# RNN and LSTM pipeline: on-chip re-slicing by VectorE in place of DMAs, two-slot buffers, and a schedule loop unrolled by two

A Trainium2 kernel in raw Bass, reviewed for correctness before it was run.

## The reference

~~~python
import numpy as np
import jax
import jax.numpy as jnp
def _softmax(x, axis=-1):
    return jax.nn.softmax(x, axis=axis)
def _gelu(x):
    return jax.nn.gelu(x, approximate=True)
def _silu(x):
    return jax.nn.silu(x)
def _sigmoid(x):
    return jax.nn.sigmoid(x)
def _layernorm(x, axis=-1, eps=1e-05):
    m = jnp.mean(x, axis=axis, keepdims=True)
    v = jnp.var(x, axis=axis, keepdims=True)
    return (x - m) / jnp.sqrt(v + eps)
def _scatter_add(tgt, idx, src, axis=0):
    return tgt.at[idx].add(src)
def _segment_sum(src, seg, n):
    return jax.ops.segment_sum(src, seg, n)
kernel_name = 'mk_cond_resid_d2_seqx_r2_a05498'
def setup_inputs(seed: int=0):
    np.random.seed(seed)
    _w = jnp.asarray
    def _rec_inputs():
        import jax
        import jax.numpy as jnp
        _rk = jax.random.key(seed)
        x = -0.000125 + 0.9999 * jax.random.normal(jax.random.fold_in(_rk, 1), (32, 128, 512), jnp.float32)
        _lenS = 128 - jax.random.randint(jax.random.fold_in(_rk, 7), (32,), 0, max(1, 128 // 4) + 1, jnp.int32)
        _lenS2 = 128 - jax.random.randint(jax.random.fold_in(_rk, 8), (32,), 0, max(1, 128 // 4) + 1, jnp.int32)
        cond_1024 = -0.00493535 + 1.00056 * jax.random.normal(jax.random.fold_in(_rk, 11), (32, 512), jnp.float32)
        return (x, cond_1024)
    x, cond_1024 = _rec_inputs()
    def _L0_cond_setup():
        import jax, jax.numpy as jnp
        import numpy as np
        N, T, D, H = (64, 256, 512, 512)
        key = jax.random.key(seed)
        k1, k2, k3, k4 = jax.random.split(key, 4)
        x = jax.random.normal(k1, (N, T, D), dtype=jnp.float32)
        h0 = jax.random.normal(k2, (N, H), dtype=jnp.float32)
        Wx = jax.random.normal(k3, (D, H), dtype=jnp.float32) / np.sqrt(D)
        Wh = jax.random.normal(k4, (H, H), dtype=jnp.float32) / np.sqrt(H)
        b = jnp.zeros((H,), dtype=jnp.float32)
        return {'x': x, 'h0': h0, 'Wx': Wx, 'Wh': Wh, 'b': b}
    _L0_cond_all = _L0_cond_setup()
    _L0_cond_in = {k: v for k, v in _L0_cond_all.items() if k in ('Wx', 'Wh', 'b')}
    del _L0_cond_all
    def _L1_cond_setup():
        import jax, jax.numpy as jnp
        import numpy as np
        import math
        N, T, D, H = (64, 256, 512, 512)
        key = jax.random.key(seed)
        k1, k2, k3, k4 = jax.random.split(key, 4)
        x = jax.random.normal(k1, (N, T, D), dtype=jnp.float32)
        h0 = jax.random.normal(k2, (N, H), dtype=jnp.float32)
        Wx = jax.random.normal(k3, (D, 4 * H), dtype=jnp.float32) / math.sqrt(D)
        Wh = jax.random.normal(k4, (H, 4 * H), dtype=jnp.float32) / math.sqrt(H)
        b = jnp.zeros((4 * H,), dtype=jnp.float32)
        return {'x': x, 'h0': h0, 'Wx': Wx, 'Wh': Wh, 'b': b}
    _L1_cond_all = _L1_cond_setup()
    _L1_cond_in = {k: v for k, v in _L1_cond_all.items() if k in ('Wx', 'Wh', 'b')}
    del _L1_cond_all
    return {'x': x, 'cond_1024': cond_1024, 'L0_cond_Wx': _L0_cond_in['Wx'], 'L0_cond_Wh': _L0_cond_in['Wh'], 'L0_cond_b': _L0_cond_in['b'], 'L1_cond_Wx': _L1_cond_in['Wx'], 'L1_cond_Wh': _L1_cond_in['Wh'], 'L1_cond_b': _L1_cond_in['b']}
def reference(x, cond_1024, L0_cond_Wx, L0_cond_Wh, L0_cond_b, L1_cond_Wx, L1_cond_Wh, L1_cond_b):
    import jax
    import jax.numpy as jnp
    def _L0_cond_ref(x, h0, Wx, Wh, b):
        import jax, jax.numpy as jnp
        import numpy as np
        N, T, D, H = (64, 256, 512, 512)
        xW = jnp.einsum('ntd,dh->nth', x, Wx) + b
        xW_t = jnp.swapaxes(xW, 0, 1)
        def step(prev_h, xw):
            next_h = jnp.tanh(prev_h @ Wh + xw)
            return (next_h, next_h)
        _, h_t = jax.lax.scan(step, h0, xW_t)
        return jnp.swapaxes(h_t, 0, 1)
    def _L1_cond_ref(x, h0, Wx, Wh, b):
        import jax, jax.numpy as jnp
        import numpy as np
        import math
        N, T, D, H = (64, 256, 512, 512)
        Hdim = h0.shape[1]
        xW = jnp.einsum('ntd,dg->ntg', x, Wx) + b
        def step(carry, xw_t):
            prev_h, prev_c = carry
            a = xw_t + prev_h @ Wh
            i = jax.nn.sigmoid(a[:, :Hdim])
            f = jax.nn.sigmoid(a[:, Hdim:2 * Hdim])
            o = jax.nn.sigmoid(a[:, 2 * Hdim:3 * Hdim])
            g = jnp.tanh(a[:, 3 * Hdim:])
            next_c = f * prev_c + i * g
            next_h = o * jnp.tanh(next_c)
            return ((next_h, next_c), next_h)
        c0 = jnp.zeros_like(h0)
        _, hs = jax.lax.scan(step, (h0, c0), jnp.swapaxes(xW, 0, 1))
        return jnp.swapaxes(hs, 0, 1)
    x = x + _L0_cond_ref(x, cond_1024, L0_cond_Wx, L0_cond_Wh, L0_cond_b)
    x = x + _L1_cond_ref(x, cond_1024, L1_cond_Wx, L1_cond_Wh, L1_cond_b)
    return x
_drawn_inputs = setup_inputs
def setup_inputs(seed=0):
    import zlib
    import numpy as np
    out = dict(_drawn_inputs(seed))
    spreads = {'L0_cond_b': (0.0, 0.1), 'L1_cond_b': (0.0, 0.295)}
    factors = {}
    for name, (base, spread) in spreads.items():
        noise = np.random.default_rng([zlib.crc32(name.encode()), seed]).standard_normal(out[name].shape)
        drawn = base * np.exp(spread * noise) if base else spread * noise
        out[name] = jnp.asarray(drawn.astype(out[name].dtype))
    for name, factor in factors.items():
        out[name] = (out[name] * factor).astype(out[name].dtype)
    return out
~~~

## The kernel before

This version passed the check below.

~~~python
from contextlib import ExitStack
import concourse.bass as bass
from concourse import mybir
ALU = mybir.AluOpType
ACT = mybir.ActivationFunctionType
F32 = mybir.dt.float32
F32R = mybir.dt.float32r
P = 128
TG = 4
STAGES = 5
DMA = 16
def rnn_lstm_kernel(nc, x, h0, WxR, WhR, bR, WxL, WhL, bL, out):
    B, T, D = x.shape
    H = WhR.shape[0]
    J = H // P
    G = WhL.shape[1] // H
    GU = G * P
    NG = T // TG
    assert D == H and B * J == P and TG * B == P and J == TG and GU == 512
    ctx = ExitStack()
    with ctx:
        def sb(name, shape, dt=F32):
            return ctx.enter_context(nc.sbuf_tensor(name, shape, dt))
        def bank(name):
            return ctx.enter_context(nc.psum_tensor(name, [P, 512], F32))
        def sem(name):
            return ctx.enter_context(nc.semaphore(name))
        wxl_hi = sb("wxl_hi", [P, J, G * H], F32R)
        wxl_lo = sb("wxl_lo", [P, J, G * H], F32R)
        whl = sb("whl", [P, J, G * H])
        wxr_hi = sb("wxr_hi", [P, J, H], F32R)
        wxr_lo = sb("wxr_lo", [P, J, H], F32R)
        whr = sb("whr", [P, J, H])
        bias_l = sb("bias_l", [P, J, G, P])
        bias_r = sb("bias_r", [P, H])
        ident = sb("ident", [P, P])
        x_rows = sb("x_rows", [P, D])
        xT_hi = sb("xT_hi", [P, J, P], F32R)
        xT_lo = sb("xT_lo", [P, J, P], F32R)
        xT = sb("xT", [P, J, TG, B])
        yT = sb("yT", [P, J, TG, B])
        yT_hi = sb("yT_hi", [P, J, P], F32R)
        yT_lo = sb("yT_lo", [P, J, P], F32R)
        xr_rows = sb("xr_rows", [P, H])
        xr_sliced = sb("xr_sliced", [P, TG, P])
        xl_rows = sb("xl_rows", [P, J, GU])
        xl_sliced = sb("xl_sliced", [P, TG, GU])
        x_sliced = sb("x_sliced", [P, TG, P])
        y_new = sb("y_new", [P, TG, P])
        y_mid = sb("y_mid", [P, TG, P])
        y_old = sb("y_old", [P, TG, P])
        result = sb("result", [P, TG, P])
        h0_sliced = sb("h0_sliced", [P, P])
        pre_r = sb("pre_r", [P, P])
        h_r = sb("h_r", [P, P])
        hT_r = sb("hT_r", [P, J, B])
        pre_l = sb("pre_l", [P, GU])
        gates = sb("gates", [P, GU])
        fc = sb("fc", [P, P])
        ig = sb("ig", [P, P])
        c = sb("c", [P, P])
        tanh_c = sb("tanh_c", [P, P])
        h_l = sb("h_l", [P, P])
        hT_l = sb("hT_l", [P, J, B])
        stage = [xl_rows, xl_sliced]
        ps_l = bank("ps_l")
        ps_r = bank("ps_r")
        ps_tr = bank("ps_tr")
        ps_tl = bank("ps_tl")
        ps_xt = bank("ps_xt")
        ps_xr = bank("ps_xr")
        ps_xl = [bank("ps_xl0"), bank("ps_xl1")]
        s_h0 = sem("h0_loaded")
        s_wxr = sem("wxr_loaded")
        s_whr = sem("whr_loaded")
        s_wxl = [sem("wxl_loaded0"), sem("wxl_loaded1")]
        s_whl = sem("whl_loaded")
        s_bias_r = sem("bias_r_loaded")
        s_bias_l = sem("bias_l_loaded")
        s_ident0 = sem("ident_zeroed")
        s_ident = sem("ident_ready")
        s_c0 = sem("c_zeroed")
        w_hi = sem("weights_high")
        w_split = sem("weights_split")
        x_rows_in = sem("x_rows_in")
        x_sliced_in = sem("x_sliced_in")
        x_T = sem("x_transposed")
        xT_high = sem("xT_high")
        xT_split = sem("xT_split")
        xT_whole = sem("xT_whole")
        xr_mm = sem("xr_product")
        xr_out = sem("xr_evacuated")
        xr_moved = sem("xr_moved")
        rnn_mm = sem("rnn_product")
        rnn_pre = sem("rnn_preactivation")
        rnn_h = sem("rnn_h")
        rnn_T = sem("rnn_h_transposed")
        rnn_hT = sem("rnn_hT")
        y_done = sem("y_step")
        yT_done = sem("yT_step")
        yT_high = sem("yT_high")
        yT_split = sem("yT_split")
        y_mid_ready = sem("y_new_to_mid")
        y_shift = sem("y_mid_to_old")
        xl_mm = sem("xl_product")
        xl_out = sem("xl_evacuated")
        xl_moved = sem("xl_moved")
        lstm_mm = sem("lstm_product")
        lstm_pre = sem("lstm_preactivation")
        lstm_act = sem("lstm_activation")
        lstm_fc = sem("lstm_products_of_c")
        lstm_c = sem("lstm_c")
        lstm_h = sem("lstm_h")
        lstm_T = sem("lstm_h_transposed")
        lstm_hT = sem("lstm_hT")
        out_done = sem("out_step")
        stored = sem("out_stored")
        FIRST_FULL, LAST_FULL = STAGES, NG - 2
        def schedule(eng, step):
            for n in range(FIRST_FULL):
                step(n, n)
            with eng.Fori(FIRST_FULL, LAST_FULL + 1) as n:
                step(n, FIRST_FULL)
            for n in range(LAST_FULL + 1, NG + STAGES - 1):
                step(n, n)
        def works(at, stage_of):
            return 0 <= at - stage_of < NG
        def wait(eng, s, value):
            if not (isinstance(value, int) and value <= 0):
                eng.wait_ge(s, value)
        def sliced_dram(t, first):
            v = t.rearrange("b t (j u) -> j b t u", j=J)
            return [v[j, :, bass.ds(first, TG), :] for j in range(J)]
        block = ctx.enter_context(nc.Block())
        @block.sync
        def _(sp):
            def load_x_rows(group):
                for t in range(TG):
                    src = x.rearrange("b t d -> t b d")[bass.ds(group * TG + t, 1), :, :]
                    sp.dma_start(x_rows[t * B:(t + 1) * B, :], src.rearrange("t b d -> (t b) d")).then_inc(x_rows_in, DMA)
            def load_x_sliced(group):
                for j, src in enumerate(sliced_dram(x, group * TG)):
                    sp.dma_start(x_sliced[j * B:(j + 1) * B, :, :], src).then_inc(x_sliced_in, DMA)
            def load_wxl(k):
                sp.dma_start(stage[(k + 1) % 2][:, :, :].rearrange("p a n -> p (a n)"),
                             WxL[k * P:(k + 1) * P, :]).then_inc(s_wxl[k % 2], DMA)
            def store(group):
                sp.wait_ge(out_done, TG * (group + 1))
                for j, dst in enumerate(sliced_dram(out, group * TG)):
                    sp.dma_start(dst, result[j * B:(j + 1) * B, :, :]).then_inc(stored, DMA)
            def shift_old(n):
                sp.wait_ge(y_mid_ready, DMA * (n - 2))
                sp.dma_start(y_old[:, :, :], y_mid[:, :, :]).then_inc(y_shift, DMA)
            load_x_rows(0)
            for j in range(J):
                sp.dma_start(h0_sliced[j * B:(j + 1) * B, :], h0[:, j * P:(j + 1) * P]).then_inc(s_h0, DMA)
            sp.dma_start(stage[0][:, :, :], WxR.rearrange("(k p) n -> p k n", p=P)).then_inc(s_wxr, DMA)
            sp.dma_start(whr[:, :, :], WhR.rearrange("(k p) n -> p k n", p=P)).then_inc(s_whr, DMA)
            sp.dma_start(bias_r[:, :], bass.AP(tensor=bR.tensor, offset=0, ap=[[0, P], [1, H]])).then_inc(s_bias_r, DMA)
            for j in range(J):
                sp.dma_start(bias_l[:, j, :, :], bass.AP(tensor=bL.tensor, offset=j * P, ap=[[0, P], [H, G], [1, P]])
                             ).then_inc(s_bias_l, DMA)
            load_wxl(0)
            sp.wait_ge(w_split, 1)
            load_wxl(1)
            sp.dma_start(whl[:, :, :], WhL.rearrange("(k p) n -> p k n", p=P)).then_inc(s_whl, DMA)
            def body(n, at):
                if at == 2:
                    for k in (2, 3):
                        sp.wait_ge(w_split, k)
                        load_wxl(k)
                if works(at, 1):
                    wait(sp, y_done, (n - 1) * TG)
                    load_x_sliced(n - 1)
                if works(at, 3):
                    for j in range(J):
                        if j == 0 and works(at, 4):
                            sp.wait_ge(lstm_pre, 2 * TG * (n - 3))
                        if j == J - 1:
                            if works(at, 4):
                                store(n - 4)
                            shift_old(n)
                        sp.wait_ge(xl_out, J * (n - 3) + j + 1)
                        for t in range(TG):
                            sp.dma_start(xl_sliced[j * B:(j + 1) * B, t, :], xl_rows[t * B:(t + 1) * B, j, :]
                                         ).then_inc(xl_moved, DMA)
                elif works(at, 4):
                    store(n - 4)
                if works(at, 2):
                    if works(at, 3):
                        sp.wait_ge(y_shift, DMA * (n - 2))
                    sp.wait_ge(y_done, TG * (n - 1))
                    sp.dma_start(y_mid[:, :, :], y_new[:, :, :]).then_inc(y_mid_ready, DMA)
                if works(at + 1, 0):
                    sp.wait_ge(x_T, J * (n + 1))
                    load_x_rows(n + 1)
                if works(at, 1):
                    if works(at, 2):
                        sp.wait_ge(rnn_pre, TG * (n - 1))
                    sp.wait_ge(xr_out, n)
                    for t in range(TG):
                        for j in range(J):
                            sp.dma_start(xr_sliced[j * B:(j + 1) * B, t, :],
                                         xr_rows[t * B:(t + 1) * B, j * P:(j + 1) * P]).then_inc(xr_moved, DMA)
            schedule(sp, body)
            sp.wait_ge(stored, DMA * J * NG)
        def per_step(step):
            def body(n, at):
                for t in range(TG):
                    step(n, at, t)
            return body
        @block.gpsimd
        def _(pool):
            nc.gpsimd.memset(ident[:, :], 0.0).then_inc(s_ident0, 1)
            pool.wait_ge(s_ident0, 1)
            nc.gpsimd.affine_select(out=ident[:, :], in_=ident[:, :], compare_op=ALU.not_equal, fill=1.0, base=0,
                                    pattern=[[-1, P]], channel_multiplier=1).then_inc(s_ident, 1)
            def step(n, at, t):
                if works(at, 4):
                    s = (n - 4) * TG + t
                    if t == 0:
                        wait(pool, stored, DMA * J * (n - 4))
                        pool.wait_ge(y_shift, DMA * (n - 3))
                    pool.wait_ge(lstm_h, s + 1)
                    nc.gpsimd.tensor_tensor(result[:, t, :], y_old[:, t, :], h_l[:, :], ALU.add).then_inc(out_done, 1)
                if works(at, 2):
                    s = (n - 2) * TG + t
                    if t == 0:
                        pool.wait_ge(x_sliced_in, DMA * J * (n - 1))
                        wait(pool, y_mid_ready, DMA * (n - 2))
                    pool.wait_ge(rnn_h, s + 1)
                    nc.gpsimd.tensor_tensor(y_new[:, t, :], x_sliced[:, t, :], h_r[:, :], ALU.add).then_inc(y_done, 1)
                    if t == 0:
                        pool.wait_ge(xT_whole, n - 1)
                        wait(pool, yT_split, n - 2)
                    pool.wait_ge(rnn_hT, s + 2)
                    nc.gpsimd.tensor_tensor(yT[:, :, t, :], xT[:, :, t, :], hT_r[:, :, :], ALU.add).then_inc(yT_done, 1)
                if t == TG - 1:
                    if works(at, 1):
                        pool.wait_ge(xT_split, n)
                        if works(at, 2):
                            pool.wait_ge(yT_done, (n - 1) * TG)
                        nc.gpsimd.tensor_tensor(xT[:, :, :, :].rearrange("p k t b -> p (k t b)"),
                                                xT_hi[:, :, :].bitcast(F32).rearrange("p k m -> p (k m)"),
                                                xT_lo[:, :, :].bitcast(F32).rearrange("p k m -> p (k m)"),
                                                ALU.add).then_inc(xT_whole, 1)
            schedule(pool, per_step(step))
        @block.scalar
        def _(act):
            def split_high(loaded, value, src, dst):
                act.wait_ge(loaded, value)
                nc.scalar.activation(dst, src, ACT.Copy).then_inc(w_hi, 1)
            split_high(s_wxr, DMA, stage[0][:, :, :], wxr_hi[:, :, :])
            act.wait_ge(rnn_T, 1)
            nc.scalar.activation(hT_r[:, :, :].rearrange("p k b -> p (k b)"), ps_tr[:, 0:P], ACT.Copy).then_inc(rnn_hT, 1)
            def step(n, at, t):
                if works(at, 4):
                    s = (n - 4) * TG + t
                    act.wait_ge(lstm_pre, 2 * s + 1)
                    nc.scalar.activation(gates[:, 0:2 * P], pre_l[:, 0:2 * P], ACT.Sigmoid).then_inc(lstm_act, 1)
                    act.wait_ge(lstm_pre, 2 * s + 2)
                    nc.scalar.activation(gates[:, 3 * P:GU], pre_l[:, 3 * P:GU], ACT.Tanh).then_inc(lstm_act, 1)
                    nc.scalar.activation(gates[:, 2 * P:3 * P], pre_l[:, 2 * P:3 * P], ACT.Sigmoid).then_inc(lstm_act, 1)
                    act.wait_ge(lstm_c, s + 1)
                    nc.scalar.activation(tanh_c[:, :], c[:, :], ACT.Tanh).then_inc(lstm_act, 1)
                if works(at, 2):
                    s = (n - 2) * TG + t
                    act.wait_ge(rnn_pre, s + 1)
                    wait(act, y_done, s)
                    nc.scalar.activation(h_r[:, :], pre_r[:, :], ACT.Tanh).then_inc(rnn_h, 1)
                    act.wait_ge(rnn_T, s + 2)
                    wait(act, yT_done, s)
                    nc.scalar.activation(hT_r[:, :, :].rearrange("p k b -> p (k b)"), ps_tr[:, 0:P],
                                         ACT.Copy).then_inc(rnn_hT, 1)
                if at == 2:
                    split_high(s_wxl[t % 2], DMA * (t // 2 + 1), stage[(t + 1) % 2][:, :, :].rearrange("p a n -> p (a n)"),
                               wxl_hi[:, t, :])
                if t == TG - 1:
                    if works(at, 2):
                        act.wait_ge(yT_done, (n - 1) * TG)
                        if works(at, 3):
                            act.wait_ge(xl_mm, (n - 2) * J)
                        nc.scalar.activation(yT_hi[:, :, :].rearrange("p k m -> p (k m)"),
                                             yT[:, :, :, :].rearrange("p k t b -> p (k t b)"), ACT.Copy).then_inc(yT_high, 1)
                    if works(at, 0):
                        act.wait_ge(x_T, (n + 1) * J)
                        if works(at, 1):
                            act.wait_ge(xr_mm, n)
                            act.wait_ge(xT_whole, n)
                        nc.scalar.activation(xT_hi[:, :, :].rearrange("p k m -> p (k m)"), ps_xt[:, :],
                                             ACT.Copy).then_inc(xT_high, 1)
            schedule(act, per_step(step))
        @block.vector
        def _(dve):
            nc.vector.memset(c[:, :], 0.0).then_inc(s_c0, 1)
            def split_low(src, high, dst):
                return nc.vector.tensor_tensor(dst, src, high.bitcast(F32), ALU.subtract)
            dve.wait_ge(w_hi, 1)
            split_low(stage[0][:, :, :], wxr_hi[:, :, :], wxr_lo[:, :, :]).then_inc(w_split, 1)
            dve.wait_ge(rnn_hT, 1)
            nc.vector.tensor_copy(hT_l[:, :, :], hT_r[:, :, :]).then_inc(lstm_hT, 1)
            dve.wait_ge(s_bias_r, DMA)
            dve.wait_ge(s_bias_l, DMA * J)
            def step(n, at, t):
                if works(at, 4):
                    s = (n - 4) * TG + t
                    if at == 4 and t == 0:
                        dve.wait_ge(s_c0, 1)
                    if t == 0:
                        dve.wait_ge(xl_moved, DMA * J * TG * (n - 3))
                    dve.wait_ge(lstm_mm, s + 1)
                    for half in (0, 1):
                        cols = slice(half * 2 * P, (half + 1) * 2 * P)
                        nc.vector.tensor_tensor(pre_l[:, cols], ps_l[:, cols], xl_sliced[:, t, cols],
                                                ALU.add).then_inc(lstm_pre, 1)
                    dve.wait_ge(lstm_act, 4 * s + 1)
                    nc.vector.tensor_tensor(fc[:, :], gates[:, P:2 * P], c[:, :], ALU.mult).then_inc(lstm_fc, 1)
                    dve.wait_ge(lstm_act, 4 * s + 2)
                    nc.vector.tensor_tensor(ig[:, :], gates[:, 0:P], gates[:, 3 * P:GU], ALU.mult).then_inc(lstm_fc, 1)
                    dve.wait_ge(lstm_fc, 2 * s + 2)
                    nc.vector.tensor_tensor(c[:, :], fc[:, :], ig[:, :], ALU.add).then_inc(lstm_c, 1)
                if works(at, 2):
                    s = (n - 2) * TG + t
                    if t == 0:
                        dve.wait_ge(xr_moved, DMA * J * TG * (n - 1))
                    dve.wait_ge(rnn_mm, s + 1)
                    nc.vector.tensor_tensor(pre_r[:, :], ps_r[:, 0:P], xr_sliced[:, t, :], ALU.add).then_inc(rnn_pre, 1)
                if works(at, 4):
                    s = (n - 4) * TG + t
                    dve.wait_ge(lstm_act, 4 * s + 4)
                    wait(dve, out_done, s)
                    nc.vector.tensor_tensor(h_l[:, :], gates[:, 2 * P:3 * P], tanh_c[:, :], ALU.mult).then_inc(lstm_h, 1)
                    dve.wait_ge(lstm_T, s + 1)
                    nc.vector.tensor_copy(hT_l[:, :, :].rearrange("p k b -> p (k b)"), ps_tl[:, 0:P]).then_inc(lstm_hT, 1)
                if works(at, 3):
                    dve.wait_ge(xl_mm, (n - 3) * J + t + 1)
                    nc.vector.tensor_tensor(xl_rows[:, t, :], ps_xl[t % 2][:, :],
                                            bias_l[:, t, :, :].rearrange("p g u -> p (g u)"), ALU.add).then_inc(xl_out, 1)
                if at == 2:
                    dve.wait_ge(w_hi, t + 2)
                    split_low(stage[(t + 1) % 2][:, :, :].rearrange("p a n -> p (a n)"), wxl_hi[:, t, :],
                              wxl_lo[:, t, :]).then_inc(w_split, 1)
                if t == TG - 1:
                    if works(at, 1):
                        dve.wait_ge(xr_mm, n)
                        nc.vector.tensor_tensor(xr_rows[:, :], ps_xr[:, :], bias_r[:, :], ALU.add).then_inc(xr_out, 1)
                    if works(at, 2):
                        dve.wait_ge(yT_high, n - 1)
                        split_low(yT[:, :, :, :].rearrange("p k t b -> p (k t b)"),
                                  yT_hi[:, :, :].rearrange("p k m -> p (k m)"),
                                  yT_lo[:, :, :].rearrange("p k m -> p (k m)")).then_inc(yT_split, 1)
                    if works(at, 0):
                        dve.wait_ge(xT_high, n + 1)
                        split_low(ps_xt[:, :], xT_hi[:, :, :].rearrange("p k m -> p (k m)"),
                                  xT_lo[:, :, :].rearrange("p k m -> p (k m)")).then_inc(xT_split, 1)
            schedule(dve, per_step(step))
        @block.tensor
        def _(pe):
            def recurrent(ps, hT, w, cols):
                for k in range(J):
                    for j in range(J):
                        last = nc.tensor.matmul(ps[j * B:(j + 1) * B, 0:cols], hT[:, k, :], w(k, j),
                                                start=(k == 0), stop=(k == J - 1))
                return last
            def whr_slice(k, j):
                return whr[:, k, j * P:(j + 1) * P]
            def whl_slice(k, j):
                return whl[:, k, :].rearrange("p (g j u) -> p j g u", j=J, u=P)[:, j, :, :]
            def wxl_slice(w, k, j):
                return w[:, k, :].rearrange("p (g j u) -> p j g u", j=J, u=P)[:, j, :, :]
            def input_product(ps, hi, lo, w_high, w_low, k):
                nc.tensor.matmul(ps[:, :], hi, w_high, start=(k == 0), stop=False)
                nc.tensor.matmul(ps[:, :], lo, w_high, start=False, stop=False)
                return nc.tensor.matmul(ps[:, :], hi, w_low, start=False, stop=(k == J - 1))
            pe.wait_ge(s_ident, 1)
            pe.wait_ge(s_h0, DMA * J)
            nc.tensor.transpose(ps_tr[:, 0:P], h0_sliced[:, :], ident[:, :]).then_inc(rnn_T, 1)
            def step(n, at, t):
                if works(at, 4):
                    s = (n - 4) * TG + t
                    if at == 4 and t == 0:
                        pe.wait_ge(s_whl, DMA)
                    pe.wait_ge(lstm_hT, s + 1)
                    recurrent(ps_l, hT_l, whl_slice, GU).then_inc(lstm_mm, 1)
                if works(at, 2):
                    s = (n - 2) * TG + t
                    if at == 2 and t == 0:
                        pe.wait_ge(s_whr, DMA)
                    pe.wait_ge(rnn_hT, s + 1)
                    recurrent(ps_r, hT_r, whr_slice, P).then_inc(rnn_mm, 1)
                if works(at, 3):
                    if at == 3 and t == 0:
                        pe.wait_ge(w_split, 1 + J)
                    if t == 0:
                        pe.wait_ge(yT_split, n - 2)
                    if at > 3 or t >= 2:
                        pe.wait_ge(xl_out, (n - 3) * J + t - 1)
                    for k in (0, 1):
                        input_product(ps_xl[t % 2], yT_hi[:, k, :], yT_lo[:, k, :],
                                      wxl_slice(wxl_hi, k, t), wxl_slice(wxl_lo, k, t), k)
                if works(at, 2):
                    pe.wait_ge(rnn_h, s + 1)
                    nc.tensor.transpose(ps_tr[:, 0:P], h_r[:, :], ident[:, :]).then_inc(rnn_T, 1)
                if works(at, 3):
                    for k in (2, 3):
                        last = input_product(ps_xl[t % 2], yT_hi[:, k, :], yT_lo[:, k, :],
                                             wxl_slice(wxl_hi, k, t), wxl_slice(wxl_lo, k, t), k)
                    last.then_inc(xl_mm, 1)
                if works(at, 4):
                    pe.wait_ge(lstm_h, (n - 4) * TG + t + 1)
                    nc.tensor.transpose(ps_tl[:, 0:P], h_l[:, :], ident[:, :]).then_inc(lstm_T, 1)
                if works(at, 1):
                    if at == 1 and t == 0:
                        pe.wait_ge(w_split, 1)
                    if t == 0:
                        pe.wait_ge(xT_split, n)
                        wait(pe, xr_out, n - 1)
                    last = input_product(ps_xr, xT_hi[:, t, :], xT_lo[:, t, :], wxr_hi[:, t, :], wxr_lo[:, t, :], t)
                    if t == TG - 1:
                        last.then_inc(xr_mm, 1)
                if works(at, 0):
                    if t == 0:
                        pe.wait_ge(x_rows_in, DMA * TG * (n + 1))
                        wait(pe, xT_split, n)
                    nc.tensor.transpose(ps_xt[:, t * P:(t + 1) * P], x_rows[:, t * P:(t + 1) * P], ident[:, :]
                                        ).then_inc(x_T, 1)
            schedule(pe, per_step(step))
_INS = ["x", "cond_1024", "L0_cond_Wx", "L0_cond_Wh", "L0_cond_b", "L1_cond_Wx", "L1_cond_Wh", "L1_cond_b"]
def kernel(**inputs):
    import numpy as np
    import concourse.bacc as bacc
    from concourse.bass_utils import run_bass_kernel_spmd
    nc = bacc.Bacc("TRN2", target_bir_lowering=False, num_devices=1)
    arrays, args = {}, []
    for name in _INS:
        a = np.ascontiguousarray(inputs[name])
        arrays[f"in_{name}"] = a
        args.append(nc.dram_tensor(f"in_{name}", a.shape, mybir.dt.from_np(a.dtype), kind="ExternalInput").ap())
    shape = inputs["x"].shape
    out = nc.dram_tensor("out_0", shape, F32, kind="ExternalOutput").ap()
    rnn_lstm_kernel(nc, *args, out)
    r = run_bass_kernel_spmd(nc, [arrays], core_ids=[0])
    return r.results[0]["out_0"]
~~~

## The change

The kernel runs a residual RNN and then a residual LSTM as a five-stage pipeline over groups of four time steps. This version removes the SBUF-to-SBUF DMAs that moved input products from row layout to sliced layout: VectorE now adds the bias and writes each 32-partition block of PSUM straight to its place in `xr_sliced` or `xl_sliced`. The chain `y_new`, `y_mid`, `y_old` becomes two `y_sliced` buffers picked by step parity, and `xl_sliced` also gets two slots, so the steady loop advances two steps per trip. The four row loads of `x` per group become one DMA, and a ScalarE wait that the order of TensorE already implies is dropped.

~~~diff
--- before.py
+++ after.py
@@ -40,16 +40,12 @@
         xT = sb("xT", [P, J, TG, B])
         yT = sb("yT", [P, J, TG, B])
         yT_hi = sb("yT_hi", [P, J, P], F32R)
         yT_lo = sb("yT_lo", [P, J, P], F32R)
-        xr_rows = sb("xr_rows", [P, H])
         xr_sliced = sb("xr_sliced", [P, TG, P])
-        xl_rows = sb("xl_rows", [P, J, GU])
-        xl_sliced = sb("xl_sliced", [P, TG, GU])
+        xl_sliced = [sb("xl_sliced0", [P, TG, GU]), sb("xl_sliced1", [P, TG, GU])]
         x_sliced = sb("x_sliced", [P, TG, P])
-        y_new = sb("y_new", [P, TG, P])
-        y_mid = sb("y_mid", [P, TG, P])
-        y_old = sb("y_old", [P, TG, P])
+        y_sliced = [sb("y_sliced0", [P, TG, P]), sb("y_sliced1", [P, TG, P])]
         result = sb("result", [P, TG, P])
         h0_sliced = sb("h0_sliced", [P, P])
         pre_r = sb("pre_r", [P, P])
         h_r = sb("h_r", [P, P])
@@ -61,9 +57,9 @@
         c = sb("c", [P, P])
         tanh_c = sb("tanh_c", [P, P])
         h_l = sb("h_l", [P, P])
         hT_l = sb("hT_l", [P, J, B])
-        stage = [xl_rows, xl_sliced]
+        stage = xl_sliced
         ps_l = bank("ps_l")
         ps_r = bank("ps_r")
         ps_tr = bank("ps_tr")
         ps_tl = bank("ps_tl")
@@ -89,9 +85,8 @@
         xT_split = sem("xT_split")
         xT_whole = sem("xT_whole")
         xr_mm = sem("xr_product")
         xr_out = sem("xr_evacuated")
-        xr_moved = sem("xr_moved")
         rnn_mm = sem("rnn_product")
         rnn_pre = sem("rnn_preactivation")
         rnn_h = sem("rnn_h")
         rnn_T = sem("rnn_h_transposed")
@@ -99,13 +94,10 @@
         y_done = sem("y_step")
         yT_done = sem("yT_step")
         yT_high = sem("yT_high")
         yT_split = sem("yT_split")
-        y_mid_ready = sem("y_new_to_mid")
-        y_shift = sem("y_mid_to_old")
         xl_mm = sem("xl_product")
         xl_out = sem("xl_evacuated")
-        xl_moved = sem("xl_moved")
         lstm_mm = sem("lstm_product")
         lstm_pre = sem("lstm_preactivation")
         lstm_act = sem("lstm_activation")
         lstm_fc = sem("lstm_products_of_c")
@@ -118,10 +110,12 @@
         FIRST_FULL, LAST_FULL = STAGES, NG - 2
         def schedule(eng, step):
             for n in range(FIRST_FULL):
                 step(n, n)
-            with eng.Fori(FIRST_FULL, LAST_FULL + 1) as n:
+            assert (LAST_FULL + 1 - FIRST_FULL) % 2 == 0
+            with eng.Fori(FIRST_FULL, LAST_FULL, 2) as n:
                 step(n, FIRST_FULL)
+                step(n + 1, FIRST_FULL + 1)
             for n in range(LAST_FULL + 1, NG + STAGES - 1):
                 step(n, n)
         def works(at, stage_of):
             return 0 <= at - stage_of < NG
@@ -134,11 +128,10 @@
         block = ctx.enter_context(nc.Block())
         @block.sync
         def _(sp):
             def load_x_rows(group):
-                for t in range(TG):
-                    src = x.rearrange("b t d -> t b d")[bass.ds(group * TG + t, 1), :, :]
-                    sp.dma_start(x_rows[t * B:(t + 1) * B, :], src.rearrange("t b d -> (t b) d")).then_inc(x_rows_in, DMA)
+                src = x[:, bass.ds(group * TG, TG), :].rearrange("b t d -> t b d")
+                sp.dma_start(x_rows[:, :], src).then_inc(x_rows_in, DMA)
             def load_x_sliced(group):
                 for j, src in enumerate(sliced_dram(x, group * TG)):
                     sp.dma_start(x_sliced[j * B:(j + 1) * B, :, :], src).then_inc(x_sliced_in, DMA)
             def load_wxl(k):
@@ -147,11 +140,8 @@
             def store(group):
                 sp.wait_ge(out_done, TG * (group + 1))
                 for j, dst in enumerate(sliced_dram(out, group * TG)):
                     sp.dma_start(dst, result[j * B:(j + 1) * B, :, :]).then_inc(stored, DMA)
-            def shift_old(n):
-                sp.wait_ge(y_mid_ready, DMA * (n - 2))
-                sp.dma_start(y_old[:, :, :], y_mid[:, :, :]).then_inc(y_shift, DMA)
             load_x_rows(0)
             for j in range(J):
                 sp.dma_start(h0_sliced[j * B:(j + 1) * B, :], h0[:, j * P:(j + 1) * P]).then_inc(s_h0, DMA)
             sp.dma_start(stage[0][:, :, :], WxR.rearrange("(k p) n -> p k n", p=P)).then_inc(s_wxr, DMA)
@@ -171,38 +161,13 @@
                         load_wxl(k)
                 if works(at, 1):
                     wait(sp, y_done, (n - 1) * TG)
                     load_x_sliced(n - 1)
-                if works(at, 3):
-                    for j in range(J):
-                        if j == 0 and works(at, 4):
-                            sp.wait_ge(lstm_pre, 2 * TG * (n - 3))
-                        if j == J - 1:
-                            if works(at, 4):
-                                store(n - 4)
-                            shift_old(n)
-                        sp.wait_ge(xl_out, J * (n - 3) + j + 1)
-                        for t in range(TG):
-                            sp.dma_start(xl_sliced[j * B:(j + 1) * B, t, :], xl_rows[t * B:(t + 1) * B, j, :]
-                                         ).then_inc(xl_moved, DMA)
-                elif works(at, 4):
+                if works(at, 4):
                     store(n - 4)
-                if works(at, 2):
-                    if works(at, 3):
-                        sp.wait_ge(y_shift, DMA * (n - 2))
-                    sp.wait_ge(y_done, TG * (n - 1))
-                    sp.dma_start(y_mid[:, :, :], y_new[:, :, :]).then_inc(y_mid_ready, DMA)
                 if works(at + 1, 0):
                     sp.wait_ge(x_T, J * (n + 1))
                     load_x_rows(n + 1)
-                if works(at, 1):
-                    if works(at, 2):
-                        sp.wait_ge(rnn_pre, TG * (n - 1))
-                    sp.wait_ge(xr_out, n)
-                    for t in range(TG):
-                        for j in range(J):
-                            sp.dma_start(xr_sliced[j * B:(j + 1) * B, t, :],
-                                         xr_rows[t * B:(t + 1) * B, j * P:(j + 1) * P]).then_inc(xr_moved, DMA)
             schedule(sp, body)
             sp.wait_ge(stored, DMA * J * NG)
         def per_step(step):
             def body(n, at):
@@ -219,18 +184,18 @@
                 if works(at, 4):
                     s = (n - 4) * TG + t
                     if t == 0:
                         wait(pool, stored, DMA * J * (n - 4))
-                        pool.wait_ge(y_shift, DMA * (n - 3))
                     pool.wait_ge(lstm_h, s + 1)
-                    nc.gpsimd.tensor_tensor(result[:, t, :], y_old[:, t, :], h_l[:, :], ALU.add).then_inc(out_done, 1)
+                    nc.gpsimd.tensor_tensor(result[:, t, :], y_sliced[at % 2][:, t, :], h_l[:, :], ALU.add).then_inc(out_done, 1)
                 if works(at, 2):
                     s = (n - 2) * TG + t
                     if t == 0:
                         pool.wait_ge(x_sliced_in, DMA * J * (n - 1))
-                        wait(pool, y_mid_ready, DMA * (n - 2))
+                    if works(at, 4):
+                        pool.wait_ge(out_done, (n - 4) * TG + t + 1)
                     pool.wait_ge(rnn_h, s + 1)
-                    nc.gpsimd.tensor_tensor(y_new[:, t, :], x_sliced[:, t, :], h_r[:, :], ALU.add).then_inc(y_done, 1)
+                    nc.gpsimd.tensor_tensor(y_sliced[at % 2][:, t, :], x_sliced[:, t, :], h_r[:, :], ALU.add).then_inc(y_done, 1)
                     if t == 0:
                         pool.wait_ge(xT_whole, n - 1)
                         wait(pool, yT_split, n - 2)
                     pool.wait_ge(rnn_hT, s + 2)
@@ -284,9 +249,8 @@
                                              yT[:, :, :, :].rearrange("p k t b -> p (k t b)"), ACT.Copy).then_inc(yT_high, 1)
                     if works(at, 0):
                         act.wait_ge(x_T, (n + 1) * J)
                         if works(at, 1):
-                            act.wait_ge(xr_mm, n)
                             act.wait_ge(xT_whole, n)
                         nc.scalar.activation(xT_hi[:, :, :].rearrange("p k m -> p (k m)"), ps_xt[:, :],
                                              ACT.Copy).then_inc(xT_high, 1)
             schedule(act, per_step(step))
@@ -306,13 +270,13 @@
                     s = (n - 4) * TG + t
                     if at == 4 and t == 0:
                         dve.wait_ge(s_c0, 1)
                     if t == 0:
-                        dve.wait_ge(xl_moved, DMA * J * TG * (n - 3))
+                        dve.wait_ge(xl_out, J * (n - 3))
                     dve.wait_ge(lstm_mm, s + 1)
                     for half in (0, 1):
                         cols = slice(half * 2 * P, (half + 1) * 2 * P)
-                        nc.vector.tensor_tensor(pre_l[:, cols], ps_l[:, cols], xl_sliced[:, t, cols],
+                        nc.vector.tensor_tensor(pre_l[:, cols], ps_l[:, cols], xl_sliced[at % 2][:, t, cols],
                                                 ALU.add).then_inc(lstm_pre, 1)
                     dve.wait_ge(lstm_act, 4 * s + 1)
                     nc.vector.tensor_tensor(fc[:, :], gates[:, P:2 * P], c[:, :], ALU.mult).then_inc(lstm_fc, 1)
                     dve.wait_ge(lstm_act, 4 * s + 2)
@@ -321,9 +285,9 @@
                     nc.vector.tensor_tensor(c[:, :], fc[:, :], ig[:, :], ALU.add).then_inc(lstm_c, 1)
                 if works(at, 2):
                     s = (n - 2) * TG + t
                     if t == 0:
-                        dve.wait_ge(xr_moved, DMA * J * TG * (n - 1))
+                        dve.wait_ge(xr_out, n - 1)
                     dve.wait_ge(rnn_mm, s + 1)
                     nc.vector.tensor_tensor(pre_r[:, :], ps_r[:, 0:P], xr_sliced[:, t, :], ALU.add).then_inc(rnn_pre, 1)
                 if works(at, 4):
                     s = (n - 4) * TG + t
@@ -333,18 +297,27 @@
                     dve.wait_ge(lstm_T, s + 1)
                     nc.vector.tensor_copy(hT_l[:, :, :].rearrange("p k b -> p (k b)"), ps_tl[:, 0:P]).then_inc(lstm_hT, 1)
                 if works(at, 3):
                     dve.wait_ge(xl_mm, (n - 3) * J + t + 1)
-                    nc.vector.tensor_tensor(xl_rows[:, t, :], ps_xl[t % 2][:, :],
-                                            bias_l[:, t, :, :].rearrange("p g u -> p (g u)"), ALU.add).then_inc(xl_out, 1)
+                    for q in range(TG):
+                        rows = slice(q * B, (q + 1) * B)
+                        done = nc.vector.tensor_tensor(
+                            xl_sliced[(at - 3) % 2][t * B:(t + 1) * B, q, :], ps_xl[t % 2][rows, :],
+                            bias_l[rows, t, :, :].rearrange("p g u -> p (g u)"), ALU.add)
+                    done.then_inc(xl_out, 1)
                 if at == 2:
                     dve.wait_ge(w_hi, t + 2)
                     split_low(stage[(t + 1) % 2][:, :, :].rearrange("p a n -> p (a n)"), wxl_hi[:, t, :],
                               wxl_lo[:, t, :]).then_inc(w_split, 1)
                 if t == TG - 1:
                     if works(at, 1):
                         dve.wait_ge(xr_mm, n)
-                        nc.vector.tensor_tensor(xr_rows[:, :], ps_xr[:, :], bias_r[:, :], ALU.add).then_inc(xr_out, 1)
+                        for q in range(TG):
+                            for j in range(J):
+                                rows, cols = slice(q * B, (q + 1) * B), slice(j * P, (j + 1) * P)
+                                done = nc.vector.tensor_tensor(xr_sliced[j * B:(j + 1) * B, q, :], ps_xr[rows, cols],
+                                                               bias_r[rows, cols], ALU.add)
+                        done.then_inc(xr_out, 1)
                     if works(at, 2):
                         dve.wait_ge(yT_high, n - 1)
                         split_low(yT[:, :, :, :].rearrange("p k t b -> p (k t b)"),
                                   yT_hi[:, :, :].rearrange("p k m -> p (k m)"),
@@ -419,9 +392,9 @@
                     if t == TG - 1:
                         last.then_inc(xr_mm, 1)
                 if works(at, 0):
                     if t == 0:
-                        pe.wait_ge(x_rows_in, DMA * TG * (n + 1))
+                        pe.wait_ge(x_rows_in, DMA * (n + 1))
                         wait(pe, xT_split, n)
                     nc.tensor.transpose(ps_xt[:, t * P:(t + 1) * P], x_rows[:, t * P:(t + 1) * P], ident[:, :]
                                         ).then_inc(x_T, 1)
             schedule(pe, per_step(step))
~~~

## The check

The check is the build for the chip, then a run in the instruction-level simulator with its race detector on. The run must end, and the outputs must be finite and agree with the reference within bounds. The ways it can end:

A. it passes
B. a data race: two accesses to the same memory (SBUF, PSUM or DRAM) that nothing orders, a PSUM bank conflict among them
C. a semaphore race: a wait that different increments can meet, or an increment or clear that is not ordered with a wait and can change what the wait sees
D. deadlock or hang: instructions wait on each other for ever, whether the build finds the cycle, the simulator stops, or the run times out
E. NaN or inf turns up in an output or on the way
F. wrong values: finite, but they differ from the reference by more than the check allows
G. a read of memory that was never written or still holds another tile's data, or an access out of bounds
H. the build refuses the kernel: no space, an operand or instruction that the hardware rules do not allow, or a check of the builder such as low-precision accumulation
I. the chip stops the program with an error

## The review, before the run

**Loop and parity.** T=128 gives NG=32, FIRST_FULL=5 and LAST_FULL=30.
- `Fori(5, 30, 2)` yields 5, 7, …, 29. With `step(n + 1, …)` it covers 5 to 30, and the tail covers 31 to 35.
- `at` is 5 for odd n and 6 for even n, so `at % 2` equals n % 2 everywhere. No prologue-only branch is triggered.
- The largest row load inside the loop is group 31, ending at row 128. The span 25 is not a multiple of 2, so this needs an ordinary less-than loop.

**`xl_sliced`.** Step n writes slot (n-3)%2 and step n+1 reads slot (n+1)%2, which is the same slot. Within one step the written and read slots differ.
- RAW: `dve.wait_ge(xl_out, J * (n - 3))` matches four increments per step from n=3.
- WAR: the old reads raise `lstm_pre`, which precedes the `lstm_act` values that VectorE has since awaited.
- Weight staging: the last staged read of slot 0 is the split at step 2, t=3. The first product write waits for `xl_mm`, and TensorE issued that product after `w_split` reached 5. ScalarE's staged read is covered by `w_hi`.

**`xr_sliced`, one buffer.** Step n writes group n-1 after its reads for group n-2.
- WAR: VectorE waits for `xr_mm` n. TensorE passed `rnn_h` of t=3 before that product, and `rnn_h` follows `rnn_pre`.
- RAW: `dve.wait_ge(xr_out, n - 1)` counts one increment per step.
- Reuse of `ps_xr` waits for `xr_out`, and reuse of `ps_xl` waits for `xl_out` of t-2.

**Only the last copy of each burst increments.** The 4 or 16 VectorE copies rely on in-order completion, as `recurrent` already does on TensorE. VectorE is a strict FIFO by the Trainium skill's PSUM page, so the last increment covers the earlier copies.

**`y_sliced`.** Step n reads slot n%2 (group n-4) and then overwrites the same row with group n-2. `pool.wait_ge(out_done, (n - 4) * TG + t + 1)` orders that WAR.
- RAW two steps later: ScalarE waits `y_done` ≥ s before `rnn_h` s+1, and GpSimd waits for that `rnn_h`.
- Tail: nobody waits for `y_done` = 128. The last row is ordered through the later `yT_done` 128, then `yT_split`, the LSTM product and `lstm_h`. `out_done` 124 and `stored` also reach it. Both chains need in-order completion on GpSimd, which holds because every core works in order on its own partitions.

**Dropped `xr_mm` wait on ScalarE.** `x_T` ≥ 4(n+1) comes from a transpose issued after the t=3 product on TensorE. All of TensorE's reads of `xT_hi` and `xT_lo` are therefore finished.

**SP queue.** Its waits at step n concern work of step n: `y_done` 4(n-1), `out_done` 4(n-3) and `x_T` 4(n+1). Consumers of `x` need loads issued at step n-1. GpSimd needs `stored` for groups up to n-5, also issued at step n-1. No cycle appears. `x_rows_in` is now 16 per group, against `DMA * (n + 1)`.

**Layout and operands.** Block (q, j) of `ps_xr` goes to partitions 32j, time q, as the removed DMAs did. The `xl` copies map the same way, and every block is written, so nothing unset is read. Each copy has one PSUM and one SBUF input at the same start partition. Only the output quadrant differs, and all starts are multiples of 32. The VectorE hang rule needs two SBUF inputs in different quadrants, which does not occur. SBUF use falls, and the arithmetic is unchanged.

**Least trusted place.** `sp.dma_start(x_rows[:, :], src)` pairs a [128, 512] destination with a [4, 32, 512] source. The element order agrees: (t, b) flattened is the partition, followed by d. Every earlier DMA here had equal shapes on both sides, so a strict shape check would refuse this one. The Trainium skill's DMA page describes each side's slowest dimension separately and mentions copies whose two sides split their dims differently, so unequal shapes look legal. Next in doubt is how strictly the race detector treats un-incremented VectorE copies.

Chances: A 71%, B 9%, C 2%, D 4%, E 1%, F 4%, G 2%, H 6%, I 1%.

Forecast: A.

## The result

The version passed the check.

## An earlier try

An earlier version of this change failed with a data race:

~~~text
RaceCondition: Serialization hazard (Pool instruction with Q7 core 2 writing SBUF partitions 32-47 then Pool instruction with Q7 core 0 writing SBUF partitions 32-47): the earlier instruction is Pool instruction #8 and engine Pool is only synchronized with Pool instructions through #7 when the current instruction issues; two Q7 cores both reading, or both writing, the same 16 SBUF partitions at the same time can corrupt data and hang the Pool engine (seen on trn2 hardware). Make the Pool engine wait for the earlier instruction's completion before it issues the current one.
Earlier instruction:
I-280 :  PL TensorTensor wait:S[xT_split]>=1 out=[dt.float32@xT_set:[[512, 128], [1, 512]]] in=[dt.float32@xT_hi_set:[[512, 128], [1, 512]], dt.float32@xT_lo_set:[[512, 128], [1, 512]]] op=AluOpType.add  update:S[xT_whole]++1
Current instruction:
I-283 :  PL TensorTensor out=[dt.float32@xr_sliced_set+16384:[[512, 32], [1, 128]]] in=[dt.float32@xr_rows_set+128:[[512, 32], [1, 128]], dt.float32@bias_r_set+128:[[512, 32], [1, 128]]] op=AluOpType.add  update:S[xr_moved]++1
~~~

From that version to this one:

~~~diff
--- before.py
+++ after.py
@@ -41,7 +41,6 @@
         yT = sb("yT", [P, J, TG, B])
         yT_hi = sb("yT_hi", [P, J, P], F32R)
         yT_lo = sb("yT_lo", [P, J, P], F32R)
-        xr_rows = sb("xr_rows", [P, H])
         xr_sliced = sb("xr_sliced", [P, TG, P])
         xl_sliced = [sb("xl_sliced0", [P, TG, GU]), sb("xl_sliced1", [P, TG, GU])]
         x_sliced = sb("x_sliced", [P, TG, P])
@@ -87,7 +86,6 @@
         xT_whole = sem("xT_whole")
         xr_mm = sem("xr_product")
         xr_out = sem("xr_evacuated")
-        xr_moved = sem("xr_moved")
         rnn_mm = sem("rnn_product")
         rnn_pre = sem("rnn_preactivation")
         rnn_h = sem("rnn_h")
@@ -182,7 +180,6 @@
             pool.wait_ge(s_ident0, 1)
             nc.gpsimd.affine_select(out=ident[:, :], in_=ident[:, :], compare_op=ALU.not_equal, fill=1.0, base=0,
                                     pattern=[[-1, P]], channel_multiplier=1).then_inc(s_ident, 1)
-            pool.wait_ge(s_bias_r, DMA)
             def step(n, at, t):
                 if works(at, 4):
                     s = (n - 4) * TG + t
@@ -212,14 +209,6 @@
                                                 xT_hi[:, :, :].bitcast(F32).rearrange("p k m -> p (k m)"),
                                                 xT_lo[:, :, :].bitcast(F32).rearrange("p k m -> p (k m)"),
                                                 ALU.add).then_inc(xT_whole, 1)
-                        pool.wait_ge(xr_out, n)
-                        if works(at, 2):
-                            pool.wait_ge(rnn_pre, (n - 1) * TG)
-                        for q in range(TG):
-                            for j in range(J):
-                                rows, cols = slice(q * B, (q + 1) * B), slice(j * P, (j + 1) * P)
-                                nc.gpsimd.tensor_tensor(xr_sliced[j * B:(j + 1) * B, q, :], xr_rows[rows, cols],
-                                                        bias_r[rows, cols], ALU.add).then_inc(xr_moved, 1)
             schedule(pool, per_step(step))
         @block.scalar
         def _(act):
@@ -252,10 +241,6 @@
                     split_high(s_wxl[t % 2], DMA * (t // 2 + 1), stage[(t + 1) % 2][:, :, :].rearrange("p a n -> p (a n)"),
                                wxl_hi[:, t, :])
                 if t == TG - 1:
-                    if works(at, 1):
-                        act.wait_ge(xr_mm, n)
-                        wait(act, xr_moved, J * TG * (n - 1))
-                        nc.scalar.activation(xr_rows[:, :], ps_xr[:, :], ACT.Copy).then_inc(xr_out, 1)
                     if works(at, 2):
                         act.wait_ge(yT_done, (n - 1) * TG)
                         if works(at, 3):
@@ -278,6 +263,7 @@
             split_low(stage[0][:, :, :], wxr_hi[:, :, :], wxr_lo[:, :, :]).then_inc(w_split, 1)
             dve.wait_ge(rnn_hT, 1)
             nc.vector.tensor_copy(hT_l[:, :, :], hT_r[:, :, :]).then_inc(lstm_hT, 1)
+            dve.wait_ge(s_bias_r, DMA)
             dve.wait_ge(s_bias_l, DMA * J)
             def step(n, at, t):
                 if works(at, 4):
@@ -300,7 +286,7 @@
                 if works(at, 2):
                     s = (n - 2) * TG + t
                     if t == 0:
-                        dve.wait_ge(xr_moved, J * TG * (n - 1))
+                        dve.wait_ge(xr_out, n - 1)
                     dve.wait_ge(rnn_mm, s + 1)
                     nc.vector.tensor_tensor(pre_r[:, :], ps_r[:, 0:P], xr_sliced[:, t, :], ALU.add).then_inc(rnn_pre, 1)
                 if works(at, 4):
@@ -323,6 +309,14 @@
                     split_low(stage[(t + 1) % 2][:, :, :].rearrange("p a n -> p (a n)"), wxl_hi[:, t, :],
                               wxl_lo[:, t, :]).then_inc(w_split, 1)
                 if t == TG - 1:
+                    if works(at, 1):
+                        dve.wait_ge(xr_mm, n)
+                        for q in range(TG):
+                            for j in range(J):
+                                rows, cols = slice(q * B, (q + 1) * B), slice(j * P, (j + 1) * P)
+                                done = nc.vector.tensor_tensor(xr_sliced[j * B:(j + 1) * B, q, :], ps_xr[rows, cols],
+                                                               bias_r[rows, cols], ALU.add)
+                        done.then_inc(xr_out, 1)
                     if works(at, 2):
                         dve.wait_ge(yT_high, n - 1)
                         split_low(yT[:, :, :, :].rearrange("p k t b -> p (k t b)"),
~~~

## Which parts matter

Each of these was run through the same check:

- the change without its part at lines 103 to 140 (from `y_mid_ready = sem("y_new_to_mid")`) of the kernel before: failed with a data race ("RaceCondition: Single-core race (core 0) / READ(x_rows) without proper synchronization with prior op WRITE(x_rows) that updates x_rows_in to 80, but this READ only waited on x_rows_in >= 64. The prior op is SDMA packets on HWDGE queue of SP (qSPDynamicHW) engines 0,1,2,3,4,5,6,7,8,9,10,11,12,13,14,15 (#18 on engine 0). / Prior Instruction I-72 :  SP DMACopy wait:S[x_transposed]>=4 out=[dt.float32@x_rows_set:[[512, 32], [1, 512]]] in=[dt.float32@in_x_set+2048:[[65536, 32], [1, 512]]] queue=qSPDynamicHW mode=Copy oob_is_err=True cce_op=AluOpType.bypass sin")

## Why

**Moving blocks between partitions.** The earlier try decides this one. There GpSimd did the `xr` re-slicing. In the reported copy, core 0 wrote partitions 32-47 while the 128-partition add that raises `xT_whole`, in which core 2 writes 32-47, was not known to be finished. The two outputs are different tensors (`xr_sliced_set` and `xT_set`). The hazard is over which core touches which partitions, so byte addresses do not excuse it. The wait on `xr_out` did not help, nor would the one on `rnn_pre`, which step 1 does not yet issue, because neither orders Pool's own add.

Here VectorE reads `ps_xr[rows, cols]` directly and writes `xr_sliced[j * B:(j + 1) * B, q, :]`. Every GpSimd instruction left in the kernel covers all 128 partitions with inputs and output aligned, so no core writes another's partitions.

**The `x_rows` count.** The run with the part at lines 103 to 140 left out decides this one. That part holds the single load per group as well as the loop by two. With four DMAs per group the semaphore rises by 64 per group, while TensorE still waits `pe.wait_ge(x_rows_in, DMA * (n + 1))`. At n=1 that is 32, which group 0's 64 already meets, so group 1's load is not awaited. The detector reported a read that had waited for 64, which covers group 0 alone, against the write that takes the semaphore to 80, the first load of group 1; the message does not name the step of the read. In the passing version one DMA gives 16 per group, and 16(n+1) means groups 0 to n have landed. The load and the wait had to change together.

**`xr_sliced`, one buffer.** VectorE overwrites it at the end of step n after `dve.wait_ge(xr_mm, n)`. In TensorE's code the t=3 wait `pe.wait_ge(rnn_h, s + 1)` comes before the product that raises `xr_mm`, and `rnn_h` follows `rnn_pre`. So the old rows have been read. Reader and writer are both VectorE; whether its program order alone would satisfy the detector is not run.

**`xl_sliced`, two slots.** Step n writes slot (n-3)%2 and step n+1 reads slot (n+1)%2, the same one. Within a step the slots differ. `dve.wait_ge(xl_out, J * (n - 3))` matches four increments per step. The body of `Fori(FIRST_FULL, LAST_FULL, 2)` passes `at` as 5 and then 6, so slots alternate. The left-out run also restored a loop by one with `at` fixed at 5, but the `x_rows` race stopped it first, so a parity failure is not shown.

**`y_sliced`, two slots.** Step n writes group n-2 and reads group n-4, both in slot n%2. The read stands earlier in the code, and `pool.wait_ge(out_done, (n - 4) * TG + t + 1)` makes its end precede the write. The need for that wait is not run.

**Dropped `xr_mm` wait on ScalarE.** `act.wait_ge(x_T, (n + 1) * J)` needs the t=3 transpose, which stands after the t=3 product in TensorE's code, so all of TensorE's reads of `xT_hi` are done.

**One increment per burst.** Only the last of 4 or 16 VectorE copies raises `xl_out` or `xr_out`. The detector accepted this. PSUM reuse is gated by the same counts: `pe.wait_ge(xl_out, (n - 3) * J + t - 1)` demands the copy of t-2, which used the same bank.

The passing run shows that the detector found no unordered access and that the outputs are within bounds. It does not show that each wait is necessary.

## On a chip

The simulator pass leaves open whether the last copy's increment really covers the earlier copies of a burst on silicon. By the Trainium skill's VectorE page ("VectorE: DVE Perf Modes") it should: a start quadrant changes from copy to copy, in the PSUM input for `xl` and in the output for `xr`, so each copy waits for the earlier ones, and no copy has two SBUF inputs in different quadrants, which its hang rule requires. That page calls the rule a model, and no chip run is shown.

## The review in hindsight

The forecast was right. The deciding steps were the counted ones: "`x_rows_in` is now 16 per group, against `DMA * (n + 1)`", which the run with a part left out confirms from the other side, and the remark that on GpSimd "every core works in order on its own partitions", the property the earlier try lacked.

Two arguments were thinner than they looked. "VectorE is a strict FIFO" gives the order of the queue, not by itself that earlier writes have finished when the last copy increments. The change of quadrant from copy to copy is the stronger reason. The place given least trust, unequal shapes on the two sides of one `dma_start`, was argued by analogy with other transfers; the passing build settled it. The same load was delicate for its count.

## What to carry to other kernels

When several DMAs are merged into one, or one is split, recount every wait on their semaphore: a wait that counts too few per group can already be met by an earlier group, and the read then races the next load. When a copy that moves data between partitions is put on GpSimd, check which core reads and which core writes each 16 partitions against the preceding Pool instructions, even when the tensors differ. A wait on another engine's semaphore orders those Pool instructions only if the increment it waits for came after a wait, direct or through other engines, for their completion.
